# A change to a kernel

A Trainium2 kernel in Tile for eight cores. Each change is traced through the code before it is run; then its result is given, and at the end why.

## The inputs

From the reference program:

~~~python
kernel_name = 'mk_prb_d1_jaxref_r4_309c20'
def setup_float32(seed: int=0):
    np.random.seed(seed)
    _w = jnp.asarray
    def _L0_attn_setup():
        import jax, jax.numpy as jnp
        import numpy as np
        B, T, C = (8, 256, 512)
        def wkv(time_decay, time_first, k, v):
            w = -jnp.exp(time_decay)
            u = time_first
            b, t, c = k.shape
            k_t = jnp.transpose(k, (1, 0, 2))
            v_t = jnp.transpose(v, (1, 0, 2))
            def step(carry, kv):
                p, q, o = carry
                kt, vt = kv
                no = jnp.maximum(o, u + kt)
                A = jnp.exp(o - no)
                Bc = jnp.exp(u + kt - no)
                y = (A * p + Bc * vt) / (A * q + Bc)
                no2 = jnp.maximum(w + o, kt)
                A2 = jnp.exp(w + o - no2)
                B2 = jnp.exp(kt - no2)
                return ((A2 * p + B2 * vt, A2 * q + B2, no2), y)
            init = (jnp.zeros((b, c), k.dtype), jnp.zeros((b, c), k.dtype), jnp.full((b, c), -1e+38, k.dtype))
            _, y = jax.lax.scan(step, init, (k_t, v_t))
            return jnp.transpose(y, (1, 0, 2))
        key = jax.random.key(0)
        k1, k2, k3, k4, k5 = jax.random.split(key, 5)
        x = jax.random.normal(k1, (B, T, C), dtype=jnp.float32)
        W_rvk = jax.random.normal(k2, (3 * C, C), dtype=jnp.float32) / np.sqrt(C).astype(np.float32)
        W_out = jax.random.normal(k3, (C, C), dtype=jnp.float32) / np.sqrt(C).astype(np.float32)
        time_decay = jax.random.normal(k4, (C,), dtype=jnp.float32) * 0.1
        time_first = jax.random.normal(k5, (C,), dtype=jnp.float32) * 0.1
        return {'x': x, 'W_rvk': W_rvk, 'W_out': W_out, 'time_decay': time_decay, 'time_first': time_first}
    _L0_attn_in = _L0_attn_setup()
    def _L0_ffn_setup():
        import jax, jax.numpy as jnp
        import numpy as np
        B, S, H = (2, 512, 512)
        INTER = 256
        N_ROUTED = 8
        ZERO = 4
        TOTAL = N_ROUTED + ZERO
        TOP_K = 2
        SCALE = 1.5
        key = jax.random.key(0)
        k0, k1, k2, k3, k4, k5 = jax.random.split(key, 6)
        w = 0.02
        return {'hidden_states': jax.random.normal(k0, (B, S, H), jnp.float32), 'classifier_w': jax.random.normal(k1, (TOTAL, H), jnp.float32) * w, 'e_score_correction_bias': jax.random.normal(k2, (TOTAL,), jnp.float32) * w, 'gate_w': jax.random.normal(k3, (N_ROUTED, INTER, H), jnp.float32) * w, 'up_w': jax.random.normal(k4, (N_ROUTED, INTER, H), jnp.float32) * w, 'down_w': jax.random.normal(k5, (N_ROUTED, H, INTER), jnp.float32) * w}
    _L0_ffn_in = _L0_ffn_setup()
    _d = {'L0_attn_x': _L0_attn_in['x'], 'L0_attn_W_rvk': _L0_attn_in['W_rvk'], 'L0_attn_W_out': _L0_attn_in['W_out'], 'L0_attn_time_decay': _L0_attn_in['time_decay'], 'L0_attn_time_first': _L0_attn_in['time_first'], 'L0_ffn_classifier_w': _L0_ffn_in['classifier_w'], 'L0_ffn_e_score_correction_bias': _L0_ffn_in['e_score_correction_bias'], 'L0_ffn_gate_w': _L0_ffn_in['gate_w'], 'L0_ffn_up_w': _L0_ffn_in['up_w'], 'L0_ffn_down_w': _L0_ffn_in['down_w']}
    _x0 = _d['L0_attn_x']
    _d['L0_attn_x'] = jax.random.normal(jax.random.fold_in(jax.random.key(0), 1), (1, 2048, 512), dtype=_x0.dtype)
    del _x0
    return _d
def setup_inputs():
    return {k: jnp.asarray(v).astype(jnp.bfloat16) for k, v in setup_float32(0).items()}
~~~

## The kernel

This version passes the check below.

~~~python
from concourse import mybir
import concourse.bass as bass
from concourse.kernels.custom_comms.operand import get_peer_info
from concourse.libnrt import PhysicalAddress
from concourse.masks import make_identity
from concourse.replica_groups import logical_to_physical_core_id
AX = ("core_a", "core_b", "hbm")
ACT = mybir.ActivationFunctionType
ALU = mybir.AluOpType
ENG = mybir.EngineType
X = mybir.AxisListType.X
BF = mybir.dt.bfloat16
F32 = mybir.dt.float32
NEG = -1e38
T = 256
NE = 8
def input_shard_spec():
    return {"L0_attn_x": (None, AX, None)}
def kernel(tc, ins, outs):
    nc = tc.nc
    with (
        tc.sbuf_pool(name="c", bufs=1) as cp,
        tc.sbuf_pool(name="wk", bufs=3) as wk,
        tc.psum_pool(name="po", bufs=1) as po,
        tc.psum_pool(name="pg", bufs=2) as pg,
        tc.psum_pool(name="pm", bufs=2) as pm,
    ):
        with tc.manual_schedule(engines={ENG.PE, ENG.Activation, ENG.DVE, ENG.Pool}):
            body(tc, nc, ins, outs, cp, wk, po, pg, pm)
def body(tc, nc, ins, outs, cp, wk, po, pg, pm):
    V, S, G, PE = nc.vector, nc.scalar, nc.gpsimd, nc.tensor
    out = outs[0]
    x = ins["L0_attn_x"]
    w_rvk, w_out = ins["L0_attn_W_rvk"], ins["L0_attn_W_out"]
    gw, uw, dw = ins["L0_ffn_gate_w"], ins["L0_ffn_up_w"], ins["L0_ffn_down_w"]
    cw, eb = ins["L0_ffn_classifier_w"], ins["L0_ffn_e_score_correction_bias"]
    td, tf = ins["L0_attn_time_decay"], ins["L0_attn_time_first"]
    xr = x[0].rearrange("(a p) d -> p a d", p=128)
    xs = [cp.tile([128, 512], BF, name=f"xs{a}") for a in range(2)]
    small = cp.tile([12, 512], BF, name="small")
    tdr = cp.tile([4, 128], BF, name="tdr")
    tfr = cp.tile([4, 128], BF, name="tfr")
    ebb = cp.tile([128, 12], BF, name="ebb")
    nc.sync.dma_start(out=xs[0][:], in_=xr[:, 0, :])
    nc.sync.dma_start(out=xs[1][:], in_=xr[:, 1, :])
    G.dma_start(out=tdr[:], in_=td[:].rearrange("(a p) -> a p", p=128))
    S.preload_act_table(ACT.Exp)
    wvk = cp.tile([128, 4, 1024], BF, name="wvk")
    wr = cp.tile([128, 4, 512], BF, name="wr")
    wpr = [(wr, 0), (wvk, 0), (wvk, 512)]
    wo = cp.tile([128, 4, 512], BF, name="wo")
    nc.sync.dma_start_transpose(wvk[:, :, 512:1024], w_rvk[1024:1536, :])
    nc.sync.dma_start_transpose(wvk[:, :, 0:512], w_rvk[512:1024, :])
    nc.sync.dma_start_transpose(wr[:], w_rvk[0:512, :])
    gt = [cp.tile([128, 4, 512], BF, name=f"gt{e}") for e in range(NE // 2)]
    ut = [cp.tile([128, 4, 512], BF, name=f"ut{e}") for e in range(NE // 2)]
    d01 = cp.tile([128, 2, 2048], BF, name="d01")
    d23 = [cp.tile([128, 2, 1024], BF, name=f"d{e}") for e in (2, 3)]
    def load_g(e):
        nc.sync.dma_start_transpose(gt[e][:], gw[2 * e : 2 * e + 2].rearrange("e i h -> (e i) h"))
    def load_u(e):
        nc.sync.dma_start_transpose(ut[e][:], uw[2 * e : 2 * e + 2].rearrange("e i h -> (e i) h"))
    def load_d(t, e0, e1):
        nc.sync.dma_start_transpose(t[:], dw[e0:e1].rearrange("e h i -> (e h) i"))
    def dcols(e, j, c0, c1):
        t, e0 = (d01, 0) if e < 4 else (d23[e // 2 - 2], e // 2 * 2)
        return t[:, j, (e - e0) * 512 + c0 : (e - e0) * 512 + c1]
    load_g(0)
    load_u(0)
    gn = cp.tile([128, 4, 512], BF, name="gn")
    nc.sync.dma_start(out=gn[:], in_=gw[2:4].rearrange("e (a p) h -> p (e a) h", p=128))
    ident = cp.tile([128, 128], BF, name="ident")
    junk = cp.tile([128, 512], BF, name="junk")
    V.memset(junk[:], 1.0)
    make_identity(nc, ident[:])
    mhalf = cp.tile([128, 2], F32, name="mhalf")
    G.memset(mhalf[:], -0.5)
    revt = cp.tile([128, T], F32, name="revt")
    G.iota(revt[:], pattern=[[-1, T]], base=T - 1, channel_multiplier=0, allow_small_or_imprecise_dtypes=True)
    fwdt = cp.tile([128, T], F32, name="fwdt")
    G.iota(fwdt[:], pattern=[[1, T]], base=1, channel_multiplier=0, allow_small_or_imprecise_dtypes=True)
    G.dma_start(out=tfr[:], in_=tf[:].rearrange("(a p) -> a p", p=128))
    G.dma_start(out=small[:], in_=cw[:, :])
    G.dma_start(out=ebb[:], in_=eb[:].unsqueeze(0).to_broadcast([128, 12]))
    iota12 = cp.tile([128, 12], F32, name="iota12")
    G.iota(iota12[:], pattern=[[1, 12]], base=0, channel_multiplier=0, allow_small_or_imprecise_dtypes=True)
    tab = cp.tile([128, 3, 16], F32, name="tab")
    mytab = cp.tile([128, 3, 8], F32, name="mytab")
    wd = cp.tile([128, 4, 8], F32, name="wd")
    nloc = cp.tile([128, 4, T + 1], F32, name="nloc")
    G.memset(nloc[:, :, 0], NEG)
    G.memset(tab[:], 0.0)
    G.iota(tab[:, 0, 0:7], pattern=[[-T, 7]], base=6 * T, channel_multiplier=0, allow_small_or_imprecise_dtypes=True)
    G.memset(tab[:, 1, 0:7], 1.0)
    G.memset(tab[:, 2, 7:16], NEG)
    def warm(n):
        for i in range(n):
            pj = pm.tile([128, 512], F32, name="pt")
            PE.matmul(pj[:], junk[:, 0:128], junk[:], start=True, stop=True)
    warm(4)
    st = cp.tile([128, 2, 6], F32, name="st")
    mv = [cp.tile([128, 2], F32, name=f"mv{a}") for a in range(2)]
    var = cp.tile([128, 2], F32, name="var")
    rstd = cp.tile([128, 2], F32, name="rstd")
    xn = [cp.tile([128, 512], BF, name=f"xn{a}") for a in range(2)]
    tdt = cp.tile([128, 4], F32, name="tdt")
    cwt = cp.tile([128, 4, 12], BF, name="cwt")
    pt = pm.tile([128, 4, 256], BF, name="pt")
    PE.transpose(pt[:, 0, 0:4], tdr[:], ident[0:4, 0:4])
    warm(7)
    wdec = cp.tile([128, 4], F32, name="wdec")
    nwdec = cp.tile([128, 4], F32, name="nwdec")
    hu = cp.tile([128, 4], F32, name="hu")
    dk = cp.tile([128, 4, T], F32, name="dk")
    dkf = cp.tile([128, 4, T], F32, name="dkf")
    S.activation(nwdec[:], pt[:, 0, 0:4], ACT.Exp)
    S.mul(wdec[:], nwdec[:], -1.0)
    for c in range(4):
        S.activation(dk[:, c, :], revt[:], ACT.Copy, scale=wdec[:, c : c + 1])
    for c in range(2):
        S.activation(dkf[:, c, :], fwdt[:], ACT.Copy, scale=wdec[:, c : c + 1])
    for a in range(2):
        V.bn_stats(out=st[:, a, :], in_=xs[a][:])
    for a in range(2):
        V.bn_aggr(out=mv[a][:], in_=st[:, a, :])
    for a in range(2):
        V.tensor_scalar_add(var[:, a : a + 1], mv[a][:, 1:2], 1e-5)
    G.tensor_tensor(out=rstd[:], in0=var[:], in1=mhalf[:], op=ALU.pow)
    for a in range(2):
        V.tensor_scalar(out=xn[a][:], in0=xs[a][:], scalar1=mv[a][:, 0:1], scalar2=rstd[:, a : a + 1], op0=ALU.subtract, op1=ALU.mult)
    pid = G.partition_id()
    G.tensor_copy(mytab[:], tab[:, :, bass.ds(7 - pid, 8)])
    xnt = cp.tile([128, 4, T], BF, name="xnt")
    pts = [pm.tile([128, 4, 256], BF, name="pt") for _ in range(2)]
    for a in range(2):
        for c in range(4):
            PE.transpose(pts[c // 2][:, c % 2, a * 128 : (a + 1) * 128], xn[a][:, c * 128 : (c + 1) * 128], ident[:])
    V.tensor_copy(xnt[:, 0:2, :], pts[0][:, 0:2, :])
    S.copy(xnt[:, 2:4, :], pts[1][:, 0:2, :])
    for c in range(2, 4):
        S.activation(dkf[:, c, :], fwdt[:], ACT.Copy, scale=wdec[:, c : c + 1])
    for c in range(4):
        V.scalar_tensor_tensor(out=wd[:, c, :], in0=mytab[:, 0, :], scalar=wdec[:, c : c + 1], in1=mytab[:, 2, :], op0=ALU.mult, op1=ALU.add)
    ksb = cp.tile([128, 4, T], F32, name="ksb")
    vsb = cp.tile([128, 4, T], BF, name="vsb")
    thr = cp.tile([128, 4, T], BF, name="thr")
    def proj(i, h):
        ps = pg.tile([128, 2, T], F32, name="gu"[h])
        for j in range(2):
            w, d0 = wpr[i]
            d0 += (2 * h + j) * 128
            for c in range(4):
                PE.matmul(ps[:, j, :], w[:, c, d0 : d0 + 128], xnt[:, c, :], start=(c == 0), stop=(c == 3))
        return ps
    summ = cp.tile([128, 3, 4], F32, name="summ")
    nego = cp.tile([128, 4], F32, name="nego")
    kd = cp.tile([128, 4, T], F32, name="kd")
    ke = cp.tile([128, 4, T], F32, name="ke")
    scr = cp.tile([128, T], F32, name="scr")
    mc = cp.tile([128, 4, T], F32, name="mc")
    mx = cp.tile([128, 2], F32, name="mx")
    pr = cp.tile([128, 2, 12], F32, name="pr")
    sm = cp.tile([128, 2], F32, name="sm")
    bi = cp.tile([128, 2, 12], F32, name="bi")
    m8 = cp.tile([128, 2, 8], F32, name="m8")
    i8 = cp.tile([128, 2, 8], mybir.dt.uint32, name="i8")
    i8f = cp.tile([128, 2, 8], F32, name="i8f")
    wt = cp.tile([128, 2, 12], F32, name="wt")
    wt2 = cp.tile([128, 2, 12], F32, name="wt2")
    wtb = cp.tile([128, 2, 8], BF, name="wtb")
    wz = cp.tile([128, 2], F32, name="wz")
    mloc = cp.tile([128, 4, T], F32, name="mloc")
    def nscan(c):
        V.tensor_tensor_scan(out=nloc[:, c, 1:], data0=ksb[:, c, :], data1=wdec[:, c : c + 1].to_broadcast([128, T]), initial=NEG, op0=ALU.max, op1=ALU.add)
    for h in range(2):
        hs = slice(2 * h, 2 * h + 2)
        ps = proj(2, h)
        S.copy(ksb[:, hs, :], ps[:])
        G.tensor_tensor(out=mc[:, hs, :], in0=dkf[:, hs, :], in1=ksb[:, hs, :], op=ALU.subtract)
        for c in (2 * h, 2 * h + 1):
            V.tensor_tensor_reduce(out=kd[:, c, :], in0=ksb[:, c, :], in1=dk[:, c, :], scale=1.0, scalar=NEG, op0=ALU.add, op1=ALU.max, accum_out=summ[:, 0, c : c + 1])
        V.tensor_scalar_mul(nego[:, hs], summ[:, 0, hs], -1.0)
    def chunk_q(c):
        S.activation(ke[:, c, :], kd[:, c, :], ACT.Exp, bias=nego[:, c : c + 1], accum_out=summ[:, 1, c : c + 1])
    def chunk_p(h, ps):
        S.copy(vsb[:, 2 * h : 2 * h + 2, :], ps[:])
        for c in (2 * h, 2 * h + 1):
            V.tensor_tensor_reduce(out=scr[:], in0=ke[:, c, :], in1=vsb[:, c, :], scale=1.0, scalar=0.0, op0=ALU.mult, op1=ALU.add, accum_out=summ[:, 2, c : c + 1])
    pt = pm.tile([128, 4, 256], BF, name="pt")
    for c in range(4):
        PE.transpose(pt[:, c, 0:12], small[0:12, c * 128 : (c + 1) * 128], ident[0:12, 0:12])
    PE.transpose(pt[:, 0, 16:20], tfr[:], ident[0:4, 0:4])
    V.tensor_copy(tdt[:], pt[:, 0, 16:20])
    V.tensor_copy(cwt[:], pt[:, :, 0:12])
    G.tensor_tensor(out=hu[:], in0=nwdec[:], in1=tdt[:], op=ALU.subtract)
    G.tensor_scalar_mul(hu[:], hu[:], 0.5)
    chunk_q(0)
    chunk_q(1)
    nscan(0)
    chunk_p(0, proj(1, 0))
    chunk_q(2)
    chunk_q(3)
    vps = proj(1, 1)
    lg = pm.tile([128, 4, 128], F32, name="pt")
    for a in range(2):
        for c in range(4):
            PE.matmul(lg[:, a, 0:12], xnt[:, c, a * 128 : (a + 1) * 128], cwt[:, c, :], start=(c == 0), stop=(c == 3))
    nscan(1)
    V.tensor_reduce(out=mx[:], in_=lg[:, 0:2, 0:12], axis=X, op=ALU.max, negate=True)
    chunk_p(1, vps)
    for a in range(2):
        S.activation(pr[:, a, :], lg[:, a, 0:12], ACT.Exp, bias=mx[:, a : a + 1], accum_out=sm[:, a : a + 1])
    allsum = cp.tile([128, 8, 12], F32, name="allsum")
    with tc.collective(replica_groups=[list(range(8))], shared_outs=[allsum[:]], sems=1) as cc:
        (recv,) = cc.sems
        cc.remote_dma_broadcast_einops(allsum[:], summ[:].rearrange("p a b -> p (a b)"), remote_sem=recv, repeat="R p f -> S p R f")
        cc.wait_inc(recv, 16, acquire=[allsum[:]])
    load_u(1)
    load_d(d01, 0, 4)
    for e in (2, 3):
        load_g(e)
        load_u(e)
        if e == 3:
            nc.sync.dma_start_transpose(wo[:], w_out[:, :])
        load_d(d23[e - 2], 2 * e, 2 * e + 2)
    for h in range(2):
        ps = proj(0, h)
        S.activation(thr[:, 2 * h : 2 * h + 2, :], ps[:], ACT.Tanh, scale=0.5)
    for c in range(2, 4):
        nscan(c)
    for h in range(2):
        hs = slice(2 * h, 2 * h + 2)
        G.tensor_tensor(out=mloc[:, hs, :], in0=nloc[:, hs, 0:T], in1=ksb[:, hs, :], op=ALU.subtract)
    G.tensor_scalar(out=thr[:], in0=thr[:], scalar1=0.5, scalar2=0.5, op0=ALU.mult, op1=ALU.add)
    def route_a():
        V.reciprocal(sm[:], sm[:])
        for a in range(2):
            V.tensor_scalar_mul(pr[:, a, :], pr[:, a, :], sm[:, a : a + 1])
        V.tensor_add(bi[:], pr[:], ebb[:].unsqueeze(1).to_broadcast([128, 2, 12]))
        for a in range(2):
            V.max(out=m8[:, a, :], in_=bi[:, a, :])
        V.tensor_scalar_mul(pr[:], pr[:], 1.5)
        for a in range(2):
            V.max_index(out=i8[:, a, :], in_max=m8[:, a, :], in_values=bi[:, a, :])
    def route_b():
        for a in range(2):
            V.scalar_tensor_tensor(out=wt[:, a, :], in0=iota12[:], scalar=i8f[:, a, 0:1], in1=pr[:, a, :], op0=ALU.is_equal, op1=ALU.mult)
            V.scalar_tensor_tensor(out=wt2[:, a, :], in0=iota12[:], scalar=i8f[:, a, 1:2], in1=pr[:, a, :], op0=ALU.is_equal, op1=ALU.mult)
        V.tensor_add(wt[:], wt[:], wt2[:])
    dg = cp.tile([128, 2, 128], BF, name="dg")
    def route_c():
        V.tensor_copy(wtb[:], wt[:, :, 0:8])
        V.tensor_reduce(out=wz[:], in_=wt[:, :, 8:12], axis=X, op=ALU.add)
        for a in range(2):
            V.tensor_scalar_mul(dg[:, a, :], ident[:], wz[:, a : a + 1])
    wbc = cp.tile([128, NE, T], BF, name="wbc")
    def bcast(e2):
        pb = pm.tile([128, 2, T], F32, name="pt")
        for j in range(2):
            for a in range(2):
                PE.matmul(pb[:, j, a * 128 : (a + 1) * 128], wtb[:, a, 2 * e2 + j : 2 * e2 + j + 1].to_broadcast([128, 128]), ident[:], start=True, stop=True)
        return e2, pb
    def bcast_out(e2, pb):
        S.copy(wbc[:, 2 * e2 : 2 * e2 + 2, :], pb[:])
    acc = [po.tile([128, 512], F32, name=f"acc{a}") for a in range(2)]
    def half_up(e, w, tag, t0, n):
        ps = pg.tile([128, 2, T], F32, name=tag)
        for j in range(2):
            i0 = (e % 2) * 256 + j * 128
            for c in range(4):
                PE.matmul(ps[:, j, 0:n], w[:, c, i0 : i0 + 128], xnt[:, c, t0 : t0 + n], start=(c == 0), stop=(c == 3))
        return ps
    def gate(e, t0=0, n=T):
        return half_up(e, gt[e // 2], "g", t0, n)
    def up(e, t0=0, n=T):
        return half_up(e, ut[e // 2], "u", t0, n)
    def gate_up(e, t0=0, n=T):
        return e, gate(e, t0, n), up(e, t0, n), t0, n
    def act_silu(e, pgt, put, t0, n, last=None):
        s = wk.tile([128, 2, T], BF, name="s")
        h = wk.tile([128, 2, T], BF, name="h")
        S.activation(s[:, :, 0:n], pgt[:, :, 0:n], ACT.Silu)
        V.tensor_mul(h[:, :, 0:n], put[:, :, 0:n], s[:, :, 0:n])
        return weigh(e, h, t0, n, last)
    def weigh(e, h, t0, n, last=None):
        ac = wk.tile([128, 2, T], BF, name="ac", bufs=9)
        (last or G).tensor_tensor(out=ac[:, :, 0:n], in0=h[:, :, 0:n], in1=wbc[:, e, t0 : t0 + n].unsqueeze(1).to_broadcast([128, 2, n]), op=ALU.mult)
        return e, ac, t0, n
    def tanh_act(e, pgt, put, t0, n):
        th = wk.tile([128, 2, T], BF, name="th")
        ub = wk.tile([128, 2, T], BF, name="ub")
        S.activation(th[:], pgt[:], ACT.Tanh, scale=0.5)
        S.activation(ub[:], put[:], ACT.Copy, scale=0.5)
        return e, pgt, th, ub
    def tanh_mul(e, pgt, th, ub):
        h = wk.tile([128, 2, T], BF, name="h")
        V.scalar_tensor_tensor(out=h[:], in0=th[:], scalar=1.0, in1=pgt[:], op0=ALU.add, op1=ALU.mult)
        V.tensor_mul(h[:], h[:], ub[:])
        return e, h, 0, T
    banks = [(acc[0], 0, 0, 512), (acc[1], 1, 0, 256)]
    def residual(b):
        ps, a, c0, c1 = banks[b]
        PE.matmul(ps[:, 0 : c1 - c0], ident[:], xs[a][:, c0:c1], start=True, stop=False)
    def residual_z(b):
        ps, a, c0, c1 = banks[b]
        PE.matmul(ps[:, 0 : c1 - c0], dg[:, a, :], xn[a][:, c0:c1], start=False, stop=False)
    def down(e, ac, t0, n, b, stop=False):
        ps, a, c0, c1 = banks[b]
        o = a * 128 - t0
        for j in range(2):
            PE.matmul(ps[:, 0 : c1 - c0], ac[:, j, o : o + 128], dcols(e, j, c0, c1), start=False, stop=stop and j == 1)
    def down2(x):
        for b in range(len(banks)):
            down(*x, b)
    def wout(b):
        ps, a, c0, c1 = banks[b]
        for c in range(4):
            PE.matmul(ps[:, 0 : c1 - c0], yt[:, c, a * 128 : (a + 1) * 128], wo[:, c, c0:c1], start=False, stop=False)
    asv = allsum[:].rearrange("p r (a c) -> p a c r", a=3)
    oc = cp.tile([128, 4, 8], F32, name="oc")
    O = cp.tile([128, 4], F32, name="O")
    ec = cp.tile([128, 4, 8], F32, name="ec")
    qc = cp.tile([128, 4, 8], F32, name="qc")
    qc2 = cp.tile([128, 4, 8], F32, name="qc2")
    P0 = cp.tile([128, 4], F32, name="P0")
    Q0 = cp.tile([128, 4], F32, name="Q0")
    pfull = cp.tile([128, 4, T + 1], BF, name="pfull")
    qfull = cp.tile([128, 4, T + 1], BF, name="qfull")
    m = cp.tile([128, 4, T], F32, name="m")
    a2 = cp.tile([128, 4, T], BF, name="a2")
    b2 = cp.tile([128, 4, T], BF, name="b2")
    bv = cp.tile([128, 4, T], BF, name="bv")
    sg = cp.tile([128, 4, T], BF, name="sg")
    t1 = cp.tile([128, 4, T], BF, name="t1")
    t2 = cp.tile([128, 4, T], F32, name="t2")
    rec = cp.tile([128, 4, T], BF, name="rec")
    t3 = cp.tile([128, 4, T], BF, name="t3")
    r1 = cp.tile([128, 4, T], F32, name="r1")
    r2 = cp.tile([128, 4, T], F32, name="r2")
    yt = cp.tile([128, 4, T], BF, name="yt")
    def decays_m(h):
        for c in (2 * h, 2 * h + 1):
            V.scalar_tensor_tensor(out=m[:, c, :], in0=mc[:, c, :], scalar=O[:, c : c + 1], in1=mloc[:, c, :], op0=ALU.add, op1=ALU.max)
    def decays(h):
        hs = slice(2 * h, 2 * h + 2)
        S.activation(r1[:, hs, :], m[:, hs, :], ACT.Relu)
        S.activation(b2[:, hs, :], r1[:, hs, :], ACT.Exp, scale=-1.0)
        S.activation(r2[:, hs, :], m[:, hs, :], ACT.Relu, scale=-1.0)
        S.activation(a2[:, hs, :], r2[:, hs, :], ACT.Exp, scale=-1.0)
        G.tensor_tensor(out=bv[:, hs, :], in0=b2[:, hs, :], in1=vsb[:, hs, :], op=ALU.mult)
    def bonus(c):
        S.activation(sg[:, c, :], m[:, c, :], ACT.Tanh, bias=hu[:, c : c + 1], scale=0.5)
    def scan_q(c):
        V.tensor_tensor_scan(out=qfull[:, c, 1:], data0=a2[:, c, :], data1=b2[:, c, :], initial=Q0[:, c : c + 1], op0=ALU.mult, op1=ALU.add)
    def scan_p(c):
        V.tensor_tensor_scan(out=pfull[:, c, 1:], data0=a2[:, c, :], data1=bv[:, c, :], initial=P0[:, c : c + 1], op0=ALU.mult, op1=ALU.add)
        G.tensor_tensor(out=t1[:, c, :], in0=pfull[:, c, 0:T], in1=vsb[:, c, :], op=ALU.subtract)
    def mix_den():
        V.tensor_scalar(out=sg[:], in0=sg[:], scalar1=0.5, scalar2=0.5, op0=ALU.mult, op1=ALU.add)
        V.scalar_tensor_tensor(out=t2[:], in0=qfull[:, :, 0:T], scalar=-1.0, in1=sg[:], op0=ALU.add, op1=ALU.mult)
    def mix_num(h):
        hs = slice(2 * h, 2 * h + 2)
        V.tensor_mul(t1[:, hs, :], t1[:, hs, :], sg[:, hs, :])
        V.tensor_add(t1[:, hs, :], t1[:, hs, :], vsb[:, hs, :])
        V.tensor_mul(t3[:, hs, :], t1[:, hs, :], thr[:, hs, :])
    g0 = gate_up(0)
    pw = [pm.tile([128, 2, 512], BF, name="pt") for _ in range(2)]
    for c in range(4):
        for a in range(4):
            PE.transpose(pw[c // 2][:, c % 2, a * 128 : (a + 1) * 128], gn[:, a, c * 128 : (c + 1) * 128], ident[:])
    g1 = gate_up(1)
    for a in range(2):
        residual(a)
    x0 = tanh_act(*g0)
    for h in range(2):
        S.copy(gt[1][:, 2 * h : 2 * h + 2, :], pw[h][:])
    route_a()
    V.tensor_add(oc[:], asv[:, 0], wd[:])
    V.tensor_copy(i8f[:], i8[:])
    V.tensor_reduce(out=O[:], in_=oc[:], axis=X, op=ALU.max)
    V.tensor_sub(oc[:], oc[:], O[:].unsqueeze(2).to_broadcast([128, 4, 8]))
    decays_m(0)
    S.activation(r1[:, 0:2, :], m[:, 0:2, :], ACT.Relu)
    S.activation(b2[:, 0:2, :], r1[:, 0:2, :], ACT.Exp, scale=-1.0)
    G.tensor_tensor(out=bv[:, 0:2, :], in0=b2[:, 0:2, :], in1=vsb[:, 0:2, :], op=ALU.mult)
    S.activation(ec[:], oc[:], ACT.Exp)
    x1 = tanh_act(*g1)
    S.activation(r2[:, 0:2, :], m[:, 0:2, :], ACT.Relu, scale=-1.0)
    S.activation(a2[:, 0:2, :], r2[:, 0:2, :], ACT.Exp, scale=-1.0)
    h0 = tanh_mul(*x0)
    route_b()
    route_c()
    h1 = tanh_mul(*x1)
    g2 = gate_up(2)
    b0 = bcast(0)
    b1 = bcast(1)
    bcast_out(*b0)
    a0 = weigh(*h0)
    bcast_out(*b1)
    a1 = weigh(*h1)
    x2 = tanh_act(*g2)
    decays_m(1)
    V.tensor_mul(ec[:], ec[:], mytab[:, 1, :].unsqueeze(1).to_broadcast([128, 4, 8]))
    V.tensor_mul(qc[:], ec[:], asv[:, 1])
    V.tensor_mul(qc2[:], ec[:], asv[:, 2])
    V.tensor_reduce(out=Q0[:], in_=qc[:], axis=X, op=ALU.add)
    V.tensor_reduce(out=P0[:], in_=qc2[:], axis=X, op=ALU.add)
    V.tensor_copy(qfull[:, :, 0], Q0[:])
    V.tensor_copy(pfull[:, :, 0], P0[:])
    decays(1)
    scan_q(0)
    scan_q(1)
    h2 = tanh_mul(*x2)
    a2_ = weigh(*h2)
    for a in range(2):
        residual_z(a)
    g3 = gate_up(3)
    scan_p(0)
    scan_p(1)
    x3 = tanh_act(*g3)
    for c in range(4):
        bonus(c)
    scan_q(2)
    scan_q(3)
    h3 = tanh_mul(*x3)
    a3_ = weigh(*h3)
    mix_den()
    scan_p(2)
    scan_p(3)
    down2(a0)
    down2(a1)
    b2_ = bcast(2)
    b3_ = bcast(3)
    bcast_out(*b2_)
    bcast_out(*b3_)
    g4 = gate_up(4)
    x4 = tanh_act(*g4)
    S.preload_act_table_set("natural_log_exp_and_others")
    h4 = tanh_mul(*x4)
    a4_ = weigh(*h4)
    mix_num(0)
    S.activation(t2[:], t2[:], ACT.Ln, bias=1.0)
    S.activation(rec[:], t2[:], ACT.Exp, scale=-1.0)
    S.preload_act_table(ACT.Silu)
    mix_num(1)
    down2(a2_)
    g5 = gate_up(5)
    down2(a3_)
    V.tensor_mul(yt[:], t3[:], rec[:])
    a5_ = act_silu(*g5, last=V)
    of = [[cp.tile([128, 256], BF, name=f"of{a}{i}") for i in range(2)] for a in range(2)]
    g60 = gate_up(6, 0, 128)
    a60 = act_silu(*g60, last=V)
    down2(a4_)
    banks.append((pm.tile([128, 512], F32, name="pt"), 1, 256, 512))
    residual(2)
    residual_z(2)
    for x in (a0, a1, a2_):
        down(*x, 2)
    wout(0)
    g70 = gate_up(7, 0, 128)
    a70 = act_silu(*g70, last=V)
    down(*a5_, 0)
    down(*a60, 0)
    down(*a70, 0, stop=True)
    S.copy(of[0][0][:], acc[0][:, 0:256])
    V.tensor_copy(of[0][1][:], acc[0][:, 256:512])
    g61 = gate_up(6, 128, 128)
    a61 = act_silu(*g61, last=V)
    g71 = gate_up(7, 128, 128)
    a71 = act_silu(*g71, last=V)
    down(*a5_, 1)
    wout(1)
    down(*a61, 1)
    down(*a71, 1, stop=True)
    S.copy(of[1][0][:], banks[1][0][:, 0:256])
    for x in (a3_, a4_, a5_):
        down(*x, 2)
    wout(2)
    down(*a61, 2)
    down(*a71, 2, stop=True)
    S.copy(of[1][1][:], banks[2][0][:, 0:256])
    pieces = ((0, 0), (0, 1), (1, 0), (1, 1))
    groups = ((1, 4), (4, 8))
    every = [[cp.tile([128, r1 - r0, 256], BF, name=f"every{i}{r0}") for r0, r1 in groups] for i in range(len(pieces))]
    outv = out[0].rearrange("(r a p) d -> a p r d", r=8, a=2)
    with tc.collective(replica_groups=[list(range(8))], shared_outs=[t[:] for ts in every for t in ts], sems=2 * len(pieces)) as cc:
        for arm in tc.SwitchCoreId([ENG.Pool, ENG.SP], n=128):
            rank = arm.logical % 8
            base = arm.logical - rank
            def place(r):
                return PhysicalAddress.from_phys(logical_to_physical_core_id(base + r, arm.node_id_4))
            to = get_peer_info(arm.pa, place(0))
            if rank == 0:
                cc.wait_entry_barrier(synchronizes=[t[:] for ts in every for t in ts])
            for i, (a, h) in enumerate(pieces):
                cols = slice(h * 256, h * 256 + 256)
                if rank == 0:
                    nc.sync.dma_start(out=outv[a, :, 0, cols], in_=of[a][h][:])
                for k, (r0, r1) in enumerate(groups):
                    sem = cc.sems[2 * i + k]
                    if rank == 0:
                        total = sum(bin(get_peer_info(place(r), place(0)).peer_dma_mask).count("1") for r in range(r0, r1))
                        cc.wait_inc(sem, total, acquire=[every[i][k][:]])
                        nc.sync.dma_start(out=outv[a, :, r0:r1, cols], in_=every[i][k][:])
                    elif r0 <= rank < r1:
                        cc.remote_dma(
                            every[i][k][:, rank - r0, :],
                            of[a][h][:],
                            remote_sem=sem,
                            pid=to.peer_pid,
                            routing_id=to.peer_routing_id,
                            dma_engine_mask=to.peer_dma_mask,
                        )
~~~

## The check

Each version is built for the chip and then run in the instruction-level simulator with its race detector on. The run must end, and the outputs must be finite and agree with the reference within bounds. A version can fail by a data race, a semaphore race, a deadlock, NaN or inf, wrong values, a read of memory that it has not written, or a refusal by the build. The simulator fills memory that was never written with NaN and refuses most reads of bytes that still belong to an earlier tile. Tile gives a tile its slot at its first write; tiles of one tag take their slots in the order in which the code first writes them, while other ready work may be reordered; a deadlock over slots is found when the kernel is built. The race detector takes semaphore waits and drains, with what follows from them, as order. Queue order serves between TensorE's matmuls and transposes, except in the row-tile case below; on another engine it does not order a compute instruction's write after an earlier compute instruction's read, whatever the distance. It also counts as data races, when nothing orders them, two engines on one PSUM bank and 32-partition quadrant, reads included; two matmuls from different row tiles of one tiling mode into one bank and quadrant; and two Pool instructions in which different Q7 cores both read or both write the same 16 partitions, the cores being counted from each operand's start partition. A wait on an engine's compute instruction covers its earlier compute instructions. Most reads of SBUF or PSUM bytes last written under another tensor's name are refused, padding included.

## Change 1, to the kernel above

~~~diff
--- before.py
+++ after.py
@@ -54,17 +54,15 @@
     nc.sync.dma_start_transpose(wr[:], w_rvk[0:512, :])
     gt = [cp.tile([128, 4, 512], BF, name=f"gt{e}") for e in range(NE // 2)]
     ut = [cp.tile([128, 4, 512], BF, name=f"ut{e}") for e in range(NE // 2)]
-    d01 = cp.tile([128, 2, 2048], BF, name="d01")
-    d23 = [cp.tile([128, 2, 1024], BF, name=f"d{e}") for e in (2, 3)]
+    dt = [cp.tile([128, 2, 1024], BF, name=f"d{e}") for e in range(NE // 2)]
     def load_g(e):
         nc.sync.dma_start_transpose(gt[e][:], gw[2 * e : 2 * e + 2].rearrange("e i h -> (e i) h"))
     def load_u(e):
         nc.sync.dma_start_transpose(ut[e][:], uw[2 * e : 2 * e + 2].rearrange("e i h -> (e i) h"))
-    def load_d(t, e0, e1):
-        nc.sync.dma_start_transpose(t[:], dw[e0:e1].rearrange("e h i -> (e h) i"))
+    def load_d(e):
+        nc.sync.dma_start_transpose(dt[e][:], dw[2 * e : 2 * e + 2].rearrange("e h i -> (e h) i"))
     def dcols(e, j, c0, c1):
-        t, e0 = (d01, 0) if e < 4 else (d23[e // 2 - 2], e // 2 * 2)
-        return t[:, j, (e - e0) * 512 + c0 : (e - e0) * 512 + c1]
+        return dt[e // 2][:, j, e % 2 * 512 + c0 : e % 2 * 512 + c1]
     load_g(0)
     load_u(0)
     gn = cp.tile([128, 4, 512], BF, name="gn")
@@ -216,13 +214,15 @@
         cc.remote_dma_broadcast_einops(allsum[:], summ[:].rearrange("p a b -> p (a b)"), remote_sem=recv, repeat="R p f -> S p R f")
         cc.wait_inc(recv, 16, acquire=[allsum[:]])
     load_u(1)
-    load_d(d01, 0, 4)
-    for e in (2, 3):
-        load_g(e)
-        load_u(e)
-        if e == 3:
-            nc.sync.dma_start_transpose(wo[:], w_out[:, :])
-        load_d(d23[e - 2], 2 * e, 2 * e + 2)
+    load_g(2)
+    load_u(2)
+    load_d(0)
+    load_d(1)
+    load_g(3)
+    load_u(3)
+    load_d(2)
+    nc.sync.dma_start_transpose(wo[:], w_out[:, :])
+    load_d(3)
     for h in range(2):
         ps = proj(0, h)
         S.activation(thr[:, 2 * h : 2 * h + 2, :], ps[:], ACT.Tanh, scale=0.5)
@@ -231,7 +231,6 @@
     for h in range(2):
         hs = slice(2 * h, 2 * h + 2)
         G.tensor_tensor(out=mloc[:, hs, :], in0=nloc[:, hs, 0:T], in1=ksb[:, hs, :], op=ALU.subtract)
-    G.tensor_scalar(out=thr[:], in0=thr[:], scalar1=0.5, scalar2=0.5, op0=ALU.mult, op1=ALU.add)
     def route_a():
         V.reciprocal(sm[:], sm[:])
         for a in range(2):
@@ -247,12 +246,13 @@
             V.scalar_tensor_tensor(out=wt[:, a, :], in0=iota12[:], scalar=i8f[:, a, 0:1], in1=pr[:, a, :], op0=ALU.is_equal, op1=ALU.mult)
             V.scalar_tensor_tensor(out=wt2[:, a, :], in0=iota12[:], scalar=i8f[:, a, 1:2], in1=pr[:, a, :], op0=ALU.is_equal, op1=ALU.mult)
         V.tensor_add(wt[:], wt[:], wt2[:])
-    dg = cp.tile([128, 2, 128], BF, name="dg")
     def route_c():
         V.tensor_copy(wtb[:], wt[:, :, 0:8])
         V.tensor_reduce(out=wz[:], in_=wt[:, :, 8:12], axis=X, op=ALU.add)
-        for a in range(2):
-            V.tensor_scalar_mul(dg[:, a, :], ident[:], wz[:, a : a + 1])
+    res = [cp.tile([128, 512], F32, name=f"res{a}") for a in range(2)]
+    def residual(a):
+        G.tensor_scalar_mul(res[a][:], xn[a][:], wz[:, a : a + 1])
+        G.tensor_tensor(out=res[a][:], in0=res[a][:], in1=xs[a][:], op=ALU.add)
     wbc = cp.tile([128, NE, T], BF, name="wbc")
     def bcast(e2):
         pb = pm.tile([128, 2, T], F32, name="pt")
@@ -298,17 +298,12 @@
         V.tensor_mul(h[:], h[:], ub[:])
         return e, h, 0, T
     banks = [(acc[0], 0, 0, 512), (acc[1], 1, 0, 256)]
-    def residual(b):
-        ps, a, c0, c1 = banks[b]
-        PE.matmul(ps[:, 0 : c1 - c0], ident[:], xs[a][:, c0:c1], start=True, stop=False)
-    def residual_z(b):
-        ps, a, c0, c1 = banks[b]
-        PE.matmul(ps[:, 0 : c1 - c0], dg[:, a, :], xn[a][:, c0:c1], start=False, stop=False)
     def down(e, ac, t0, n, b, stop=False):
+        start = e == 0
         ps, a, c0, c1 = banks[b]
         o = a * 128 - t0
         for j in range(2):
-            PE.matmul(ps[:, 0 : c1 - c0], ac[:, j, o : o + 128], dcols(e, j, c0, c1), start=False, stop=stop and j == 1)
+            PE.matmul(ps[:, 0 : c1 - c0], ac[:, j, o : o + 128], dcols(e, j, c0, c1), start=start and j == 0, stop=stop and j == 1)
     def down2(x):
         for b in range(len(banks)):
             down(*x, b)
@@ -356,7 +351,6 @@
         V.tensor_tensor_scan(out=pfull[:, c, 1:], data0=a2[:, c, :], data1=bv[:, c, :], initial=P0[:, c : c + 1], op0=ALU.mult, op1=ALU.add)
         G.tensor_tensor(out=t1[:, c, :], in0=pfull[:, c, 0:T], in1=vsb[:, c, :], op=ALU.subtract)
     def mix_den():
-        V.tensor_scalar(out=sg[:], in0=sg[:], scalar1=0.5, scalar2=0.5, op0=ALU.mult, op1=ALU.add)
         V.scalar_tensor_tensor(out=t2[:], in0=qfull[:, :, 0:T], scalar=-1.0, in1=sg[:], op0=ALU.add, op1=ALU.mult)
     def mix_num(h):
         hs = slice(2 * h, 2 * h + 2)
@@ -369,8 +363,6 @@
         for a in range(4):
             PE.transpose(pw[c // 2][:, c % 2, a * 128 : (a + 1) * 128], gn[:, a, c * 128 : (c + 1) * 128], ident[:])
     g1 = gate_up(1)
-    for a in range(2):
-        residual(a)
     x0 = tanh_act(*g0)
     for h in range(2):
         S.copy(gt[1][:, 2 * h : 2 * h + 2, :], pw[h][:])
@@ -384,6 +376,10 @@
     S.activation(b2[:, 0:2, :], r1[:, 0:2, :], ACT.Exp, scale=-1.0)
     G.tensor_tensor(out=bv[:, 0:2, :], in0=b2[:, 0:2, :], in1=vsb[:, 0:2, :], op=ALU.mult)
     S.activation(ec[:], oc[:], ACT.Exp)
+    G.tensor_tensor(out=ec[:], in0=ec[:], in1=mytab[:, 1, :].unsqueeze(1).to_broadcast([128, 4, 8]), op=ALU.mult)
+    G.tensor_tensor(out=qc[:], in0=ec[:], in1=asv[:, 1], op=ALU.mult)
+    G.tensor_tensor(out=qc2[:], in0=ec[:], in1=asv[:, 2], op=ALU.mult)
+    G.tensor_scalar(out=thr[:], in0=thr[:], scalar1=0.5, scalar2=0.5, op0=ALU.mult, op1=ALU.add)
     x1 = tanh_act(*g1)
     S.activation(r2[:, 0:2, :], m[:, 0:2, :], ACT.Relu, scale=-1.0)
     S.activation(a2[:, 0:2, :], r2[:, 0:2, :], ACT.Exp, scale=-1.0)
@@ -395,31 +391,27 @@
     b0 = bcast(0)
     b1 = bcast(1)
     bcast_out(*b0)
+    G.tensor_copy(qfull[:, :, 0], Q0[:])
+    G.tensor_copy(pfull[:, :, 0], P0[:])
     a0 = weigh(*h0)
     bcast_out(*b1)
     a1 = weigh(*h1)
     x2 = tanh_act(*g2)
     decays_m(1)
-    V.tensor_mul(ec[:], ec[:], mytab[:, 1, :].unsqueeze(1).to_broadcast([128, 4, 8]))
-    V.tensor_mul(qc[:], ec[:], asv[:, 1])
-    V.tensor_mul(qc2[:], ec[:], asv[:, 2])
     V.tensor_reduce(out=Q0[:], in_=qc[:], axis=X, op=ALU.add)
     V.tensor_reduce(out=P0[:], in_=qc2[:], axis=X, op=ALU.add)
-    V.tensor_copy(qfull[:, :, 0], Q0[:])
-    V.tensor_copy(pfull[:, :, 0], P0[:])
     decays(1)
     scan_q(0)
     scan_q(1)
     h2 = tanh_mul(*x2)
     a2_ = weigh(*h2)
-    for a in range(2):
-        residual_z(a)
     g3 = gate_up(3)
     scan_p(0)
     scan_p(1)
     x3 = tanh_act(*g3)
     for c in range(4):
         bonus(c)
+    G.tensor_scalar(out=sg[:], in0=sg[:], scalar1=0.5, scalar2=0.5, op0=ALU.mult, op1=ALU.add)
     scan_q(2)
     scan_q(3)
     h3 = tanh_mul(*x3)
@@ -427,8 +419,6 @@
     mix_den()
     scan_p(2)
     scan_p(3)
-    down2(a0)
-    down2(a1)
     b2_ = bcast(2)
     b3_ = bcast(3)
     bcast_out(*b2_)
@@ -443,43 +433,38 @@
     S.activation(rec[:], t2[:], ACT.Exp, scale=-1.0)
     S.preload_act_table(ACT.Silu)
     mix_num(1)
+    down2(a0)
+    g5 = gate_up(5)
+    down2(a1)
     down2(a2_)
-    g5 = gate_up(5)
     down2(a3_)
+    banks.append((pm.tile([128, 512], F32, name="pt"), 1, 256, 512))
+    for x in (a0, a1, a2_, a3_):
+        down(*x, 2)
     V.tensor_mul(yt[:], t3[:], rec[:])
     a5_ = act_silu(*g5, last=V)
+    for a in range(2):
+        residual(a)
     of = [[cp.tile([128, 256], BF, name=f"of{a}{i}") for i in range(2)] for a in range(2)]
-    g60 = gate_up(6, 0, 128)
-    a60 = act_silu(*g60, last=V)
+    g6 = gate_up(6)
+    a6_ = act_silu(*g6, last=V)
     down2(a4_)
-    banks.append((pm.tile([128, 512], F32, name="pt"), 1, 256, 512))
-    residual(2)
-    residual_z(2)
-    for x in (a0, a1, a2_):
-        down(*x, 2)
     wout(0)
     g70 = gate_up(7, 0, 128)
     a70 = act_silu(*g70, last=V)
     down(*a5_, 0)
-    down(*a60, 0)
+    down(*a6_, 0)
     down(*a70, 0, stop=True)
-    S.copy(of[0][0][:], acc[0][:, 0:256])
-    V.tensor_copy(of[0][1][:], acc[0][:, 256:512])
-    g61 = gate_up(6, 128, 128)
-    a61 = act_silu(*g61, last=V)
+    for h in range(2):
+        V.tensor_add(of[0][h][:], acc[0][:, h * 256 : h * 256 + 256], res[0][:, h * 256 : h * 256 + 256])
     g71 = gate_up(7, 128, 128)
     a71 = act_silu(*g71, last=V)
-    down(*a5_, 1)
-    wout(1)
-    down(*a61, 1)
-    down(*a71, 1, stop=True)
-    S.copy(of[1][0][:], banks[1][0][:, 0:256])
-    for x in (a3_, a4_, a5_):
-        down(*x, 2)
-    wout(2)
-    down(*a61, 2)
-    down(*a71, 2, stop=True)
-    S.copy(of[1][1][:], banks[2][0][:, 0:256])
+    for b in (1, 2):
+        down(*a5_, b)
+        down(*a6_, b)
+        wout(b)
+        down(*a71, b, stop=True)
+        V.tensor_add(of[1][b - 1][:], banks[b][0][:, 0:256], res[1][:, b * 256 - 256 : b * 256])
     pieces = ((0, 0), (0, 1), (1, 0), (1, 1))
     groups = ((1, 4), (4, 8))
     every = [[cp.tile([128, r1 - r0, 256], BF, name=f"every{i}{r0}") for r0, r1 in groups] for i in range(len(pieces))]
~~~

### Trace

1. The hunks, in order.
 - Loads: `d01` and `d23` become four `dt[e]` of [128, 2, 1024] bf16; `dcols` and `load_d` are re-indexed.
 - Load order: `load_g(2)`, `load_u(2)`, `load_d(0)`, `load_d(1)`, and so on; `wo` still comes before the last `load_d`.
 - The Pool rescale of `thr` leaves its place after `mloc` and reappears after the `ec` Exp.
 - `dg` goes. `res[a]` [128, 512] F32 arrives, filled on Pool from `xn`, `wz`, `xs`. The PE residual matmuls go.
 - `down` gets `start=start and j == 0` with `start = e == 0`.
 - The `sg` rescale moves from DVE in `mix_den` to Pool after the four `bonus` calls.
 - The `ec`/`qc`/`qc2` products move from DVE to Pool, just after the Exp.
 - The copies of `Q0`, `P0` into column 0 of `qfull`, `pfull` move from DVE, after the two reduces, to Pool, after `bcast_out(*b0)`.
 - The tail: downs of `a0`, `a1` move later, `banks.append` moves earlier, expert 6 is done in one piece, and outputs become `V.tensor_add` with `res`.

2. `dt` indexing. For e=0, j=0, c0=0, c1=512: `dt[0][:, 0, 0:512]`. For e=3, c0=256, c1=512: `dt[1][:, j, 768:1024]`. For e=7: `dt[3][:, j, 512+c0 : 512+c1]`. `load_d(e)` transposes `dw[2e:2e+2]`, that is 1024 rows by 256, into [128, 2, 1024], the same form as the old `d23` loads. All four are loaded, by `load_d(0)` through `load_d(3)`, before the first `down`. Bytes are unchanged: 8192 + 2·4096 = 4·4096. This closes on the four load calls.

3. SBUF space. The growth is 2·2048 − 512 = 3584 bytes per partition. Large tiles: weights `wvk`, `wr`, `wo`, `gt`, `ut`, `dt`, `gn` make about 69,600; `every` is 4·7·512 = 14,336; `wk` is 3·4·1024 + 9·1024 = 21,504; with the F32 and bf16 scan tiles and small ones the total is near 204,300. The Trainium skill gives about 208 KiB usable, 212,992 bytes. Roughly 8 KiB remain, so space is not the failure.

4. `thr`. The Tanh of `proj(0, h)` writes it, the Pool rescale now runs after the `qc2` product, and the reader is `mix_num`, which comes much later: `V.tensor_mul(t3[:, hs, :], t1[:, hs, :], thr[:, hs, :])`. Writer and reader are in program order, so the tracked dependence covers it.

5. `ec` products on Pool. `ec` is written by `S.activation(ec[:], oc[:], ACT.Exp)` directly above. `mytab` was written by a Pool copy, `allsum` by the collective with its wait. All operands are in SBUF, which Pool may read, and all are F32. `qc` and `qc2` are read by the two reduces, which come later in the code. This closes.

6. The column-0 copies. The new lines are `G.tensor_copy(qfull[:, :, 0], Q0[:])` and `G.tensor_copy(pfull[:, :, 0], P0[:])`, between `bcast_out(*b0)` and `a0 = weigh(*h0)`. Who writes `Q0` before that? A walk back through the code: `Q0 = cp.tile([128, 4], F32, name="Q0")` only names the tile. `decays_m(0)`, the Exp and the Pool products do not name it; `route_a`, `route_b` and `route_c` do not either. `scan_q` reads `Q0` as `initial` but is first called later. The sole writer is `V.tensor_reduce(out=Q0[:], in_=qc[:], axis=X, op=ALU.add)`, which stands after `a1 = weigh(*h1)`, `x2 = tanh_act(*g2)` and `decays_m(1)`. The same holds for `P0` and the reduce from `qc2`.

7. Can order rescue this? Dependences are taken from the order in which instructions are traced. At the Pool copy there is no earlier write of `Q0`, so there is no read-after-write edge to the reduce. The later reduce instead becomes a write after the read and must wait for the copy. Pool and DVE are both in `manual_schedule`, which suggests that their written order is kept. Even free reordering could not turn the edge round, since it runs from the read to the write.

8. Does an earlier use of the same tile fill it? `Q0` and `P0` are `cp` tiles with bufs=1, made once under their own names and not in a loop. Nothing was written under these names before. A tile gets its slot at the first write, and here the first access is a read. So the read meets either a tile without a slot or bytes that this tile never wrote. Should it get as far as the data, the content is the NaN fill, and `scan_q` does not read column 0, but `mix_den` does, through `qfull[:, :, 0:T]`, and `scan_p` does through `pfull[:, c, 0:T]`. NaN would then reach `t2` and `t1`. The read itself comes first.

9. `residual`. `G.tensor_scalar_mul(res[a][:], xn[a][:], wz[:, a : a + 1])` reads `wz`, written in `route_c`, called before `g2`. The add reads `xs[a]`, loaded at the start. Operands are in SBUF. Each Pool core works on its own 16 partitions with every operand starting at partition 0, so the in-place pair meets no cross-core read. The result xs + wz·xn equals what the two matmuls put into the bank. This closes.

10. Accumulation flags. Bank `acc[0]` first gets `down(a0)` with e=0, j=0, start=True, then j=1 without. `acc[1]` likewise. The third bank's first write is `down(*a0, 2)` in the loop over (a0, a1, a2_, a3_). The Trainium skill says that the first matmul of a group clears the bits of its bank; each group is alone in its bank (po 2, pg 4, pm 2 make eight). Then `down2(a4_)` covers three banks. Bank 0 closes with a5, a6, a70; banks 1 and 2 with a5, a6, `wout`, a71. Expert 6 has t0=0, so o is 0 or 128; a71 has t0=128, so o=0. Each expert is counted once per bank.

11. Slots. The appended `pt` tile follows `bcast(2)` and `bcast(3)`, whose readers are two `S.copy` calls written earlier, so its slot comes free. `ac` now has nine tiles against bufs=9. `gate_up(6)` needs the slots of expert 4, freed by `tanh_mul(*x4)`, written before it. No cycle appears.

12. `sg` and outputs. The Pool rescale follows all four `bonus` writes and precedes `mix_den`. `V.tensor_add(of[..], acc[..], res[..])` has one PSUM input and one SBUF input, which VectorE may take. These close.

13. Weighing. Every other moved access has its writer earlier in the code. The two Pool copies read `Q0` and `P0` before any instruction writes them, and this holds on every schedule. The forecast is a refused read of memory never written; NaN through column 0 of `qfull` and `pfull` would be the later form of the same fault.

Verdict before the run: it reads memory that it has not written, or goes out of bounds (chance of passing: 3 in 100).

### Result

The version read memory that it had not written, or went out of bounds.

~~~text
concourse.bass_interp.WorkerFailure: Worker process crashed during simulation: 1 (exit code 1), 2 (exit code 1), 3 (exit code 1), 4 (exit code 1), 5 (exit code 1), 6 (exit code 1), 7 (exit code 1), 8 (exit code 1)
Worker 1 raised RuntimeError: Attempt to read data for sbuf tensor Q0_399 (id: 84) accessed memory that's uninitialized
(The other workers' errors are in this exception's `raised`, and on stderr.)
~~~

## Trying a fix

Step 6 found this: `sbuf tensor Q0_399` in worker 1's message is the tile `Q0`, read by the Pool copy into column 0 of `qfull` ahead of its only writer. `P0` has the same slip. Both copies must follow their reduces; they can stay on Pool.

~~~diff
--- before.py
+++ after.py
@@ -392,6 +392,4 @@
     b1 = bcast(1)
     bcast_out(*b0)
-    G.tensor_copy(qfull[:, :, 0], Q0[:])
-    G.tensor_copy(pfull[:, :, 0], P0[:])
     a0 = weigh(*h0)
     bcast_out(*b1)
@@ -401,4 +399,6 @@
     V.tensor_reduce(out=Q0[:], in_=qc[:], axis=X, op=ALU.add)
     V.tensor_reduce(out=P0[:], in_=qc2[:], axis=X, op=ALU.add)
+    G.tensor_copy(qfull[:, :, 0], Q0[:])
+    G.tensor_copy(pfull[:, :, 0], P0[:])
     decays(1)
     scan_q(0)
~~~

Each copy now has a tracked dependence on its reduce, and `mix_den` and the `t1` subtractions come later. No cycle appears: the reduces need only Pool products written earlier. No tile is added, so the space that sufficed to reach the simulator still does. The remaining risk lies in the unexercised tail: nine `ac` tiles for nine slots, the third bank's start flag, and the Pool residual. Counts and flags recount correctly, so a pass is likely. Chance of passing: 89 in 100.

The patched version passed the check.

The run confirms that with both copies behind their reduces nothing unwritten is read, and that the rest of the change passes; the patched version was not run on a chip. The patch cures the fault and keeps the copies on Pool. It gives up their early place ahead of `a0 = weigh(*h0)`. Raising the two reduces above the copies would be another place to mend.

## Why change 1 failed

The rule comes from the checker: most reads of SBUF bytes that no instruction has written are refused, and this Pool copy's is one of them. Before the change the copies ran on DVE directly after the two reduces, so each had an earlier write to depend on.

A chip would be harmed too. Column 0 would take whatever bytes SBUF held, and the first of each core's 256 tokens would be computed from those bytes (not run).

The trace in hindsight. Step 6 decided it, by walking back to the sole writer of `Q0` and finding it later in the code; step 7 closed the escape by reordering. Recounted and holding: growth 2·2048 − 512 = 3584 bytes, the weights 69,632, nine `ac` tiles, eight PSUM banks. Step 8 left open how the read would fail; the message settles it as uninitialized memory. Two details are loose, and neither bears on the failure. In step 9 the sum equals the two matmuls only up to rounding: `dg` held `wz` in bf16, while the Pool product takes it from the F32 tile. In step 11 only the "g" slot of expert 4 waits for `tanh_mul(*x4)`; its "u" slot comes free with the `ub` copy in `tanh_act(*g4)`, which is also written earlier.

To carry over. When an instruction moves to an earlier place in the code, on the same engine or another, check that the writer of each of its sources still stands ahead of it; a read traced before its only writer gets no dependence on it.
